# A change to a kernel

A Trainium2 kernel in Tile for eight cores. Each change is traced through the code before it is run; then its result is given, and at the end why.

## The inputs

From the reference program:

~~~python
kernel_name = 'mk_sandwich_d1_jaxref_r4_60825c'
~~~

The reference program's inputs, by name, type and shape, before any split over the cores:

~~~text
L0_attn_hidden_states: bfloat16 [4, 1024, 512]
L0_attn_Wq: bfloat16 [2048, 512]
L0_attn_bq: bfloat16 [2048]
L0_attn_Wk: bfloat16 [512, 512]
L0_attn_bk: bfloat16 [512]
L0_attn_Wv: bfloat16 [512, 512]
L0_attn_bv: bfloat16 [512]
L0_attn_Wo: bfloat16 [512, 2048]
L0_ffn_gate_w: bfloat16 [32, 512]
L0_ffn_bias_corr: bfloat16 [32]
L0_ffn_up_w: bfloat16 [32, 256, 512]
L0_ffn_down_w: bfloat16 [32, 512, 256]
L0_ffn_shared_up_w: bfloat16 [1024, 512]
L0_ffn_shared_down_w: bfloat16 [512, 1024]
~~~

## The kernel

This version passes the check below. Parts that the changes do not touch are left out, as marked.

~~~python
import contextlib
import numpy as np
import concourse.bass as bass
import concourse.tile as tile
from concourse import mybir
from concourse.libnrt import PhysicalAddress, get_dma_mask_from_physical, logical_to_physical_core_id
F = mybir.dt.float32
B = mybir.dt.bfloat16
U32 = mybir.dt.uint32
A = mybir.AluOpType
AF = mybir.ActivationFunctionType
X = mybir.AxisListType.X
PSUM = bass.MemoryType.PSUM
POOL = mybir.EngineType.Pool
GROUPS = [list(range(8))]
PAD = -(2.0 ** 99)
HIT = -(2.0 ** 100)
def input_shard_spec():
    c8 = ("core_a", "core_b", "hbm")
    return {
        "L0_attn_hidden_states": (("core_a", "core_b"), "hbm", None),
        "L0_attn_Wq": (c8, None),
        "L0_attn_Wo": (None, c8),
        "L0_ffn_up_w": (c8, None, None),
        "L0_ffn_down_w": (c8, None, None),
        "L0_ffn_shared_up_w": (c8, None),
        "L0_ffn_shared_down_w": (None, c8),
    }
def _phys(arm, rank):
    return logical_to_physical_core_id(arm.logical - arm.logical % 8 + rank)
def _mask(arm, src, dst):
    return get_dma_mask_from_physical(_phys(arm, src), _phys(arm, dst))
def _send(cc, arm, dst_rank, out_ap, in_ap, sem):
    pa = PhysicalAddress.from_phys(_phys(arm, dst_rank))
    cc.remote_dma(out_ap, in_ap, remote_sem=sem, pid=pa.pnc, routing_id=pa.rid,
                  dma_engine_mask=_mask(arm, arm.logical % 8, dst_rank))
def _constants():
# ... lines 38 to 45 left out
    c["iota"] = np.tile(np.arange(256)[None, :], (128, 1))
    c["row"] = 128 * rt[:, None]
    cb = np.concatenate([np.asarray(v, np.float32) for v in c.values()], 1)
    cols, off = {}, 0
    for k, v in c.items():
        cols[k] = (off, v.shape[1])
# ... lines 52 to 58 left out
        cols[k] = (off, v.shape[1])
        off += v.shape[1]
    return cb, cf, cols
def kernel(tc, ins, outs):
    import ml_dtypes
    nc = tc.nc
    V = nc.vector
# ... lines 66 to 71 left out
    xg = nc.dram_tensor("xg", [4096, 512], B)
    dense = nc.dram_tensor("dense", [4096 + 256, 512], B)
    with contextlib.ExitStack() as st:
        sb = st.enter_context(tc.tile_pool(name="sb", bufs=1))
        wk = st.enter_context(tc.tile_pool(name="wk", bufs=2))
        ps = st.enter_context(tc.tile_pool(name="ps", bufs=1, space=PSUM))
        def trp():
            return ps.tile([128, 8, 128], B, name="tr", tag="mm", bufs=4)
        def mmp(shape):
            return ps.tile(shape, F, name="mm", tag="mm", bufs=4)
        def pair(which):
            return ps.tile([128, 2, 512], F, name="pr" + which, tag="pr" + which)
        def after(dma, ins):
            tc.add_manual_dep(dma.ins, ins.ins.name,
                              mybir.DependencyInfo(mybir.DependencyClass.Sync, mybir.DependencyReason.DATA),
                              reason="the send takes the DMA engines first")
        def transpose8(blocks, dst, eng):
            tp = trp()
            for n, b_ in enumerate(blocks):
                nc.tensor.transpose(tp[:, n, :], b_, ident)
            n = len(blocks)
            if eng == "a":
                nc.scalar.copy(dst, tp[:, 0:n, :])
            else:
                V.tensor_copy(dst, tp[:, 0:n, :])
        nc.scalar.preload_act_table_set("natural_log_exp_and_others")
        x = sb.tile([128, 4, 512], B, name="x")
        cst = sb.tile([128, cb_.shape[1]], B, name="cst")
        csf = sb.tile([128, cf_.shape[1]], F, name="csf")
        early = sb.tile([128, 16384], B, name="early", tag="FIN")
        def part_of(o, cnt, pat=None, **kw):
            ap = early[:, o:o + cnt]
            return ap.rearrange(pat, **kw) if pat else ap
# ... lines 105 to 112 left out
        xT = part_of(14336, 2048, "p (t a f) -> p t a f", t=4, a=4)
        eun = sb.tile([128, 4, 2, 512], B, name="eun", tag="HS")
        edn = sb.tile([128, 4, 4, 256], B, name="edn", tag="YE")
# ... lines 116 to 121 left out
        gwn = sb.tile([32, 512], B, name="gwn")
# ... lines 123 to 125 left out
        brow = sb.tile([2, 1024], B, name="brow")
        nc.gpsimd.memset(brow[:, 0:512], 1.0)
        bqn = sb.tile([16, 128], B, name="bqn")
        gbr = sb.tile([1, 32], B, name="gbr")
# ... lines 130 to 137 left out
        zero = sb.tile([128, 544], B, name="zero")
        nc.gpsimd.memset(zero[:], 0.0)
        def C(name):
            o, n = ccol[name]
            return (csf if name in ("slot", "trash") else cst)[:, o:o + n]
        ident = C("ident")
        iota = C("iota")
        ones = sb.tile([128, 128], B, name="ones")
        V.memset(ones[:], 1.0)
        def const(v, name):
            t_ = sb.tile([128, 1], F, name=name)
            V.memset(t_[:], v)
            return t_
        eps5, eps6, neg1 = const(1e-5, "eps5"), const(1e-6, "eps6"), const(-1.0, "neg1")
        def ln_stats(src, name):
            s6 = wk.tile([128, 6], F, name=name + "6", tag="s6")
            V.bn_stats(s6[:], src)
            mv = wk.tile([128, 2], F, name=name + "mv", tag="mv")
            V.bn_aggr(mv[:], s6[:])
            rs = wk.tile([128, 1], F, name=name + "rs", tag="rs")
            nc.scalar.activation(rs[:], mv[:, 1:2], AF.Ln, bias=eps5[:])
            nc.scalar.activation(rs[:], rs[:], AF.Exp, scale=-0.5)
            return mv, rs
        xn = sb.tile([128, 4, 512], B, name="xn", tag="N")
        def ln1(t):
            mv, rs = ln_stats(x[:, t, :], f"l1{t}")
            V.tensor_scalar(xn[:, t, :], x[:, t, :], mv[:, 0:1], rs[:], A.subtract, A.mult)
            transpose8([xn[:, t, cc * 128:cc * 128 + 128] for cc in range(4)],
                       xnT[:, :, t * 128:t * 128 + 128], "a")
        big = sb.tile([128, 16384], B, name="big", tag="BIG")
        sqT = big[:, 0:8192].rearrange("p (h f) -> p h f", h=16)
        wqT = big[:, 8192:16384].rearrange("p (h c f) -> p h c f", h=16, c=4)
        for t in range(4):
            transpose8([x[:, t, cc * 128:cc * 128 + 128] for cc in range(4)], xT[:, t], "a")
        ln1(0)
        transpose8([wqn[:, h, cc * 128:cc * 128 + 128] for h in range(2) for cc in range(4)],
                   wqs.rearrange("p (h f) -> p h f", f=128), "v")
        wqd = big[:, 8192:16384].rearrange("p (r f) -> p r f", r=8)
        with tc.collective(replica_groups=GROUPS, shared_outs=[wqd], sems=1, stream="wq") as cc_:
            (s0,) = cc_.sems
            inc = cc_.remote_dma_broadcast_einops(wqd, wqs, remote_sem=s0, repeat="R p f -> S p R f")
            wq_sent = cc_.last_trigger
            cc_.wait_inc(s0, inc, acquire=[wqd])
        after(ld(out=eun[:], in_=i["ffn_up_w"].rearrange("e (h p) d -> p e h d", p=128)), wq_sent)
        after(ld(out=edn[:], in_=i["ffn_down_w"].rearrange("e (o p) h -> p e o h", p=128)), wq_sent)
# ... lines 183 to 190 left out
        for cc in range(4):
            nc.tensor.transpose(gwp[:, cc, 0:32], gwn[:, cc * 128:cc * 128 + 128], ident[0:32, 0:32])
        gwT = sb.tile([128, 4, 32], B, name="gwT")
# ... lines 194 to 196 left out
        bvb = sb.tile([128, 4, 128], F, name="bvb")
        nc.scalar.copy(bvb[:].rearrange("p g e -> p (g e)"), bvp[:])
        sk = sb.tile([128, 4, 512], B, name="sk", tag="S")
        vx = sb.tile([128, 4, 4, 129], B, name="vx", tag="T")
        nc.gpsimd.memset(vx[:, :, :, 128:129], 1.0)
        for t in range(4):
# ... lines 203 to 206 left out
            ek = wk.tile([128, 512], B, name="ek", tag="em")
# ... lines 208 to 213 left out
        kvs = sb.tile([128, 516], B, name="kvs")
# ... lines 215 to 224 left out
        kvr = sb.tile([128, 516], B, name="kvr")
        with tc.collective(replica_groups=GROUPS, shared_outs=[kvr[:]], sems=1, stream="kv") as cc_:
            (s0,) = cc_.sems
            for arm in tc.SwitchCoreId([POOL], n=128):
                r_ = arm.logical % 8
                _send(cc_, arm, r_ ^ 1, kvr[:], kvs[:], s0)
                cc_.wait_inc(s0, _mask(arm, r_ ^ 1, r_).bit_count(), acquire=[kvr[:]])
        wst = sb.tile([128, 8, 1152], B, name="wst", tag="WO")
        sst = sb.tile([128, 8, 1024], B, name="sst")
        wos = sb.tile([128, 1152], B, name="wos")
        sos = sb.tile([128, 1024], B, name="sos")
        wonp = sb.tile([128, 2, 4, 128], B, name="wonp")
# ... lines 237 to 252 left out
        with tc.collective(replica_groups=GROUPS, shared_outs=[wst[:]], sems=1, stream="wo") as cc_:
            (s0,) = cc_.sems
            inc = cc_.remote_dma_broadcast_einops(wst[:], wos[:], remote_sem=s0, repeat="R p f -> S p R f")
            cc_.wait_inc(s0, inc, acquire=[wst[:]])
        with tc.collective(replica_groups=GROUPS, shared_outs=[sst[:]], sems=1, stream="sh") as cc_:
            (s0,) = cc_.sems
            inc = cc_.remote_dma_broadcast_einops(sst[:], sos[:], remote_sem=s0, repeat="R p f -> S p R f")
            wo_sent = cc_.last_trigger
            cc_.wait_inc(s0, inc, acquire=[sst[:]])
        dflat = dense[:, :].rearrange("(a b) c -> a (b c)", b=34).rearrange("a (n f) -> a n f", n=32)
        for n in range(4):
            after(ld(out=dflat[:, 8 * n:8 * n + 8, :], in_=zero[:].unsqueeze(1).broadcast_to([128, 8, 544])), wo_sent)
        def woT(h):
            return wst[:, h // 2, (h % 2) * 512:(h % 2) * 512 + 512]
        def wg(h):
            return wst[:, h // 2, 1024 + (h % 2) * 64:1024 + (h % 2) * 64 + 64]
        def suT(hb, cc):
            return sst[:, hb, cc * 128:cc * 128 + 128]
        def sdT(hb):
            return sst[:, hb, 512:1024]
        bqp = trp()
        nc.tensor.transpose(bqp[:, 0, 0:16], bqn[:], ident[0:16, 0:16])
        bq = sb.tile([128, 16], F, name="bq")
        bq1 = sb.tile([128, 16], F, name="bq1")
        V.tensor_copy(bq[:], bqp[:, 0, 0:16])
        V.tensor_scalar(bq1[:], bq[:], 1.0, None, A.add)
        kv = sb.tile([128, 4, 129], B, name="kv")
        ksb = sb.tile([128, 4, 32], B, name="ksb")
        def qhead(h):
            qp = mmp([128, 512])
            for cc in range(4):
                nc.tensor.matmul(qp[:], lhsT=wqT[:, h, cc, :], rhs=xnT[:, cc, :], start=cc == 0, stop=cc == 3)
            eq = wk.tile([128, 512], B, name="eq", tag="eq", bufs=3)
            nc.scalar.activation(eq[:], qp[:], AF.Exp, bias=bq[:, h:h + 1])
            em = wk.tile([128, 512], B, name="em", tag="em")
            V.tensor_scalar(em[:], eq[:], 1.0, None, A.min)
            V.scalar_tensor_tensor(out=sqT[:, h, :], in0=qp[:], scalar=bq1[:, h:h + 1], in1=em[:], op0=A.add, op1=A.max)
        rr = {}
        def norm(j):
            np_ = pair("n")[:, 0, :]
            for q4 in range(4):
                nc.tensor.matmul(np_[32 * q4:32 * q4 + 32, :], lhsT=ksb[:, j // 2, :], rhs=sqT[:, 2 * j + q4 % 2, :],
                                 start=True, stop=True, tile_position=(0, 32 * q4))
            r = rr[j] = wk.tile([128, 512], F, name="r", tag="r")
            nc.scalar.activation(r[:], np_, AF.Ln, bias=eps6[:])
            nc.scalar.activation(r[:], r[:], AF.Exp, scale=-1.0)
        def attend(j):
            ap_ = pair("a")
            for a in range(2):
                for q4 in range(4):
                    c0 = 64 * a + 32 * (q4 // 2)
                    nc.tensor.matmul(ap_[32 * q4:32 * q4 + 32, a, :], lhsT=kv[:, j // 2, c0:c0 + 32], rhs=sqT[:, 2 * j + q4 % 2, :],
                                     start=True, stop=True, tile_position=(0, 32 * q4))
            V.tensor_tensor(sqT[:, 2 * j:2 * j + 2, :], ap_[:], rr[j][:].unsqueeze(1).broadcast_to([128, 2, 512]), A.mult)
        AHEAD = 1
        for j in range(8 + AHEAD + 1):
            if j == AHEAD:
                V.tensor_tensor(kv[:].rearrange("p g e -> p (g e)"), kvs[:], kvr[:], A.add)
                V.tensor_copy(ksb[:], kv[:, :, 128:129].broadcast_to([128, 4, 32]))
            if j < 8:
                qhead(2 * j)
                qhead(2 * j + 1)
            if AHEAD <= j < 8 + AHEAD:
                norm(j - AHEAD)
            if j > AHEAD:
                attend(j - AHEAD - 1)
        gbp = mmp([128, 2, 32])
        nc.tensor.matmul(gbp[:, 0, :], lhsT=ones[0:1, :], rhs=gbr[:], start=True, stop=True)
        for cc in range(4):
            nc.tensor.matmul(gbp[:, 1, :], lhsT=ones[:], rhs=gwT[:, cc, :], start=cc == 0, stop=cc == 3)
        gbg = sb.tile([128, 2, 32], F, name="gbg")
        V.tensor_copy(gbg[:], gbp[:])
        gb, gsum = gbg[:, 0, :], gbg[:, 1, :]
        lxp = mmp([128, 4, 32])
        lx = sb.tile([128, 4, 32], F, name="lx")
        for t in range(4):
            for cc in range(4):
                nc.tensor.matmul(lxp[:, t, :], lhsT=xT[:, t, cc, :], rhs=gwT[:, cc, :], start=cc == 0, stop=cc == 3)
        V.tensor_copy(lx[:], lxp[:])
        x1 = sb.tile([128, 4, 512], F, name="x1")
        x1n = sb.tile([128, 4, 512], B, name="x1n", tag="S")
        x1T = sb.tile([128, 4, 512], B, name="x1T", tag="T")
        mall = sb.tile([128, 32, 4], B, name="mall")
        wall = sb.tile([128, 32, 4], B, name="wall")
        gsp = sb.tile([128, 4, 12], F, name="gsp")
        mkp = sb.tile([128, 4, 36], F, name="mkp")
        m8 = sb.tile([128, 2, 4, 8], F, name="m8")
# ... lines 340 to 342 left out
        scp = sb.tile([128, 4, 33], F, name="scp")
        nc.gpsimd.memset(scp[:, :, 32:33], 1e-20)
        cs = sb.tile([128, 4], F, name="cs")
        xgp = xg[:, :].rearrange("(r t p) c -> t r p c", r=8, t=4)
        zps = {}
        def proj(t):
            zps[t] = pair("na"[t % 2])
            for h in range(16):
                at = sqT[:, h, t * 128:t * 128 + 128]
                nc.tensor.matmul(zps[t][:, 0, :], lhsT=at, rhs=woT(h), start=h == 0, stop=h == 15)
                last = nc.tensor.matmul(zps[t][:, 1, 0:64], lhsT=at, rhs=wg(h), start=h == 0, stop=h == 15)
            return last
        def norms(t):
            zp, lz = zps[t][:, 0, :], zps[t][:, 1, 0:64]
            u = x1[:, t, :]
            st_ = {}
            def stats(src, k):
                s6 = wk.tile([128, 6], F, name=f"s6{k}{t}", tag="s6")
                V.bn_stats(s6[:], src)
                yield
                mv = wk.tile([128, 2], F, name=f"mv{k}{t}", tag="mv" + k)
                V.bn_aggr(mv[:], s6[:])
                rs = wk.tile([128, 1], F, name=f"rs{k}{t}", tag="rs" + k)
                nc.scalar.activation(rs[:], mv[:, 1:2], AF.Ln, bias=eps5[:])
                nc.scalar.activation(rs[:], rs[:], AF.Exp, scale=-0.5)
                st_[k] = mv, rs
                yield
            yield from stats(zp, "a")
            mv, rs = st_["a"]
            V.scalar_tensor_tensor(out=u, in0=zp, scalar=rs[:], in1=x[:, t, :], op0=A.mult, op1=A.add)
            yield
            yield from stats(u, "b")
            mv2, rs2 = st_["b"]
            lg = wk.tile([128, 32], F, name="lg", tag="lg")
            V.scalar_tensor_tensor(out=lg[:], in0=lz[:, 0:32], scalar=rs[:], in1=lx[:, t, :], op0=A.mult, op1=A.add)
            yield
            V.scalar_tensor_tensor(out=lg[:], in0=lz[:, 32:64], scalar=rs[:], in1=lg[:], op0=A.mult, op1=A.add)
            yield
            V.scalar_tensor_tensor(out=lg[:], in0=gsum, scalar=mv2[:, 0:1], in1=lg[:], op0=A.mult, op1=A.subtract)
            nc.scalar.activation(exs[:, t, :], lg[:], AF.Exp, scale=rs2[:])
            yield
            nr = wk.tile([128, 1], F, name="nr", tag="nr")
            V.scalar_tensor_tensor(out=nr[:], in0=mv2[:, 0:1], scalar=-1.0, in1=rs2[:], op0=A.mult, op1=A.mult)
            nc.scalar.activation(x1n[:, t, :], u, AF.Identity, scale=rs2[:], bias=nr[:])
            yield
            V.tensor_tensor(cs[:, t:t + 1], mv[:, 0:1], rs[:], A.mult)
            yield
        def route(t0):
            tt = slice(t0, t0 + 2)
            ex = exs[:, tt, :]
            sc = scp[:, tt, 0:32]
            V.tensor_scalar(ex, ex, 1.0, None, A.add)
            yield
            V.reciprocal(sc, ex)
            yield
            scc = wk.tile([128, 2, 32], F, name="scc", tag="scc")
            V.tensor_tensor(scc[:], sc, gb.unsqueeze(1).broadcast_to([128, 2, 32]), A.add)
            yield
            v4 = scc[:].rearrange("p t (g k) -> p (t g) k", k=4)
            mx = wk.tile([128, 16, 2], F, name="mx", tag="mx")
            sm = wk.tile([128, 16, 2], F, name="sm", tag="sm")
            V.tensor_tensor(mx[:], v4[:, :, 0:2], v4[:, :, 2:4], A.max)
            V.tensor_tensor(sm[:], v4[:, :, 0:2], v4[:, :, 2:4], A.add)
            yield
            ga = wk.tile([128, 16], F, name="ga", tag="ga")
            gm = wk.tile([128, 16], F, name="gm", tag="gm")
            V.tensor_tensor(ga[:], mx[:, :, 0], mx[:, :, 1], A.add)
            V.tensor_tensor(gm[:], sm[:, :, 0], sm[:, :, 1], A.max)
            yield
            V.tensor_tensor(gsp[:, tt, 0:8], ga[:].rearrange("p (t g) -> p t g", g=8), gm[:].rearrange("p (t g) -> p t g", g=8), A.max)
            yield
            for t in (t0, t0 + 1):
                V.max(m8[:, 0, t, :], gsp[:, t, :])
            yield
            V.memset(m8[:, 0, tt, 4:8], PAD)
            yield
            gr = wk.tile([128, 2, 12], F, name="gr", tag="gr")
            for t in (t0, t0 + 1):
                V.match_replace(gr[:, t - t0, :], m8[:, 0, t, :], gsp[:, t, :], HIT)
            yield
            for t in (t0, t0 + 1):
                V.scalar_tensor_tensor(out=mkp[:, t, 0:32].rearrange("p (g k) -> p g k", k=4),
                                       in0=gr[:, t - t0, 0:8].unsqueeze(2).broadcast_to([128, 8, 4]), scalar=HIT,
                                       in1=v4[:, 8 * (t - t0):8 * (t - t0) + 8], op0=A.is_equal, op1=A.mult)
            yield
            for t in (t0, t0 + 1):
                V.max(m8[:, 1, t, :], mkp[:, t, :])
            yield
            V.memset(m8[:, 1, tt, 4:8], PAD)
            yield
            mr = wk.tile([128, 2, 36], F, name="mr", tag="mr")
            for t in (t0, t0 + 1):
                V.match_replace(mr[:, t - t0, :], m8[:, 1, t, :], mkp[:, t, :], HIT)
            yield
            w = wk.tile([128, 2, 33], F, name="w", tag="w")
            ss = wk.tile([128, 2, 2], F, name="ss", tag="ss")
            for t in (t0, t0 + 1):
                V.scalar_tensor_tensor(out=w[:, t - t0, :], in0=mr[:, t - t0, 0:33], scalar=HIT, in1=scp[:, t, :],
                                       op0=A.is_equal, op1=A.mult, accum_out=ss[:, t - t0, 0:1])
            V.tensor_scalar(mall[:, :, tt], mr[:, :, 0:32].rearrange("p t e -> p e t"), HIT, None, A.is_equal)
            yield
            V.reciprocal(ss[:, :, 1], ss[:, :, 0])
            yield
            V.scalar_tensor_tensor(out=wall[:, :, tt].rearrange("p e t -> p t e"), in0=w[:, :, 0:32], scalar=2.5,
                                   in1=ss[:, :, 1:2].broadcast_to([128, 2, 32]), op0=A.mult, op1=A.mult)
            yield
        def together(*gens):
            gens = list(gens)
            while gens:
                for g in list(gens):
                    if next(g, gens) is gens:
                        gens.remove(g)
        def spread(cc_, a):
            inc = cc_.remote_dma_broadcast_einops(xgp[a], x1n[:, a, :], remote_sem=cc_.sems[a], repeat="R p f -> S R p f", exact_deps=True)
            cc_.wait_inc(cc_.sems[a], inc, acquire=[xgp[a]])
        exs = sb.tile([128, 4, 32], F, name="exs")
        euT = sb.tile([128, 4, 2, 4, 128], B, name="euT")
        edT = sb.tile([128, 4, 2, 512], B, name="edT")
        xx = sb.tile([128, 8192], B, name="xx", tag="WO")
        xe = xx[:, 0:4096].rearrange("p (s f) -> p s f", s=8)
        xeT = xx[:, 4096:8192].rearrange("p (e c f) -> p e c f", e=4, c=4)
        hs = sb.tile([128, 8, 512], B, name="hs", tag="HS")
        def blocks(n):
            e = n // 2
            tp = trp()
            if n % 2 == 0:
                src = [eun[:, e, hb, cc * 128:cc * 128 + 128] for hb in range(2) for cc in range(4)]
                dst = euT[:, e, :, :, :].rearrange("p h c f -> p (h c) f")
            else:
                src = [edn[:, e, ob, hb * 128:hb * 128 + 128] for hb in range(2) for ob in range(4)]
                dst = edT[:, e, :, :].rearrange("p h (o f) -> p (h o) f", f=128)
            for k, b_ in enumerate(src):
                nc.tensor.transpose(tp[:, k, :], b_, ident)
            return lambda: nc.scalar.copy(dst, tp[:])
        def share_up(hb):
            up = mmp([128, 512])
            for cc in range(4):
                nc.tensor.matmul(up[:], lhsT=suT(hb, cc), rhs=x1T[:, cc, :], start=cc == 0, stop=cc == 3)
            def done():
                rl = wk.tile([128, 512], B, name="rl2", tag="em")
                nc.scalar.activation(rl[:], up[:], AF.Relu)
                V.scalar_tensor_tensor(out=hs[:, hb, :], in0=up[:], scalar=0.0, in1=rl[:], op0=A.max, op1=A.mult)
            return done
        st.enter_context(tc.manual_schedule(engines={mybir.EngineType.PE, mybir.EngineType.Activation, mybir.EngineType.DVE, POOL}))
        with tc.collective(replica_groups=GROUPS, shared_outs=[xg[:, :]], sems=4, stream="xg") as cc_:
            proj(0)
            proj(1)
            together(norms(0))
            spread(cc_, 0)
            proj(2)
            together(norms(1))
            spread(cc_, 1)
            r01 = route(0)
            for _ in range(7):
                next(r01)
            proj(3)
            together(norms(2), r01)
            spread(cc_, 2)
            cp_ = [blocks(n) for n in range(4)]
            together(norms(3))
            spread(cc_, 3)
        r23 = route(2)
        for n in range(4):
            cp_[n]()
            if n < 2:
                cp_.append(blocks(4 + n))
        together(r23)
        cwp = mmp([128, 2, 128])
        nc.tensor.matmul(cwp[:, 0, :], lhsT=mall[:].rearrange("p e t -> p (e t)"), rhs=C("tri"), start=True, stop=True)
        nc.tensor.matmul(cwp[:, 1, :], lhsT=wall[:].rearrange("p e t -> p (e t)"), rhs=ident, start=True, stop=True)
        cw = sb.tile([128, 2, 128], B, name="cw")
        V.tensor_copy(cw[:], cwp[:])
        win = sb.tile([128, 2, 128], B, name="win")
        with tc.collective(replica_groups=GROUPS, shared_outs=[win[:]], sems=1, stream="wt") as cc_:
            (s0,) = cc_.sems
            inc = cc_.remote_dma_broadcast_einops(win[:].rearrange("p a f -> p (a f)"), cw[:].rearrange("p a f -> p (a f)"), remote_sem=s0,
                                                  rearrange="R (S e t) f -> S (e R t) f", sizes=dict(e=4, t=4))
            cc_.wait_inc(s0, inc, acquire=[win[:]])
        for n in range(4, 6):
            cp_[n]()
        for n in range(6, 8):
            blocks(n)()
        cin, wsl = win[:, 0, :], win[:, 1, :]
        cpp = mmp([128, 2])
        nc.tensor.matmul(cpp[:, 0:1], lhsT=C("pre"), rhs=cin[:, 127:128], start=True, stop=True)
        nc.tensor.matmul(cpp[:, 1:2], lhsT=C("inc"), rhs=cin[:, 127:128], start=True, stop=True)
        cpi = sb.tile([128, 2], F, name="cpi")
        V.tensor_copy(cpi[:], cpp[:])
        oa = sb.tile([128, 256], B, name="oa")
        oh = sb.tile([128, 256], B, name="oh")
        cpb = sb.tile([128, 128], B, name="cpb")
        nc.scalar.activation(cpb[:], ones[:], AF.Copy, scale=cpi[:, 0:1])
        V.tensor_scalar(oa[:], iota, cpi[:, 1:2], None, A.is_ge)
        V.scalar_tensor_tensor(out=oh[:], in0=iota, scalar=cpi[:, 0:1], in1=oa[:], op0=A.is_ge, op1=A.subtract)
        for t in range(4):
            transpose8([x1n[:, t, cc * 128:cc * 128 + 128] for cc in range(4)], x1T[:, :, t * 128:t * 128 + 128], "a")
        il = sb.tile([128, 8], F, name="il")
        gidx = sb.tile([128, 8], U32, name="gidx")
        def ohs(s):
            e, hf = s // 2, s % 2
            return oh[32 * e:32 * e + 32, hf * 128:hf * 128 + 128], slice(32 * e, 32 * e + 32)
        part = sb.tile([128, 4, 8, 512], B, name="part", tag="BIG")
        dv = dense[0:4096, :].rearrange("(s t p) c -> t s p c", s=8, t=4)
        rs_block = contextlib.ExitStack()
        rs = rs_block.enter_context(tc.collective(replica_groups=GROUPS, shared_outs=[part[:]], sems=4, stream="rs"))
        for e in range(4):
            gp = mmp([128, 2, 129])
            for hf in range(2):
                l_, pr = ohs(2 * e + hf)
                tp_ = (pr.start, 0)
                nc.tensor.matmul(gp[:, hf, 0:128], lhsT=l_, rhs=cin[pr, :], start=True, stop=False, tile_position=tp_)
                nc.tensor.matmul(gp[:, hf, 0:128], lhsT=l_, rhs=cpb[pr, :], start=False, stop=True, tile_position=tp_)
                nc.tensor.matmul(gp[:, hf, 128:129], lhsT=l_, rhs=C("row")[pr, :], start=True, stop=True, tile_position=tp_)
            for hf in range(2):
                s = 2 * e + hf
                j1 = wk.tile([128, 128], B, name="j1", tag="j1")
                V.tensor_scalar(j1[:], gp[:, hf, 0:128], C("slot")[:, hf:hf + 1], 0.0, A.is_le, A.add, accum_out=il[:, s:s + 1])
            s2 = slice(2 * e, 2 * e + 2)
            V.tensor_tensor(gidx[:, s2], il[:, s2], gp[:, :, 128], A.add)
            for s in (2 * e, 2 * e + 1):
                nc.gpsimd.indirect_dma_start(out=xe[:, s, :], out_offset=None, in_=xg[:, :],
                                             in_offset=bass.IndirectOffsetOnAxis(ap=gidx[:, s:s + 1], axis=0))
        gqs = [pair("n"), pair("a")]
        def gq(s):
            return gqs[s // 4][:, s // 2 % 2, s % 2 * 128:s % 2 * 128 + 128]
        for s in range(8):
            l_, pr = ohs(s)
            nc.tensor.matmul(gq(s), lhsT=l_, rhs=wsl[pr, :], start=True, stop=True, tile_position=(pr.start, 0))
        sup = [share_up(0), share_up(1)]
        ws = sb.tile([128, 8], F, name="ws")
        inv = sb.tile([128, 8], F, name="inv")
        sidx = sb.tile([128, 8], U32, name="sidx")
        def weights(e):
            for s in (2 * e, 2 * e + 1):
                j2 = wk.tile([128, 128], F, name="j2", tag="j2")
                V.scalar_tensor_tensor(out=j2[:], in0=iota[:, 0:128], scalar=il[:, s:s + 1], in1=gq(s), op0=A.is_equal, op1=A.mult, accum_out=ws[:, s:s + 1])
        ht = sb.tile([128, 4, 2, 256], B, name="ht", tag="N")
        ye = sb.tile([128, 8, 512], B, name="ye", tag="YE")
        def fetch(e):
            for hf in range(2):
                transpose8([xe[:, e * 2 + hf, cc * 128:cc * 128 + 128] for cc in range(4)],
                           xeT[:, e, :, hf * 128:hf * 128 + 128], "va"[hf])
        def up_e(e):
            hp = mmp([128, 2, 256])
            for hb in range(2):
                for cc in range(4):
                    nc.tensor.matmul(hp[:, hb, :], lhsT=euT[:, e, hb, cc, :], rhs=xeT[:, e, cc, :], start=cc == 0, stop=cc == 3)
            rl = wk.tile([128, 2, 256], B, name="rl", tag="em")
            nc.scalar.activation(rl[:], hp[:], AF.Relu)
            V.scalar_tensor_tensor(out=ht[:, e, :, :], in0=hp[:], scalar=0.0, in1=rl[:], op0=A.max, op1=A.mult)
        def down_e(e):
            yp = pair("na"[e % 2])
            first = None
            for hf in range(2):
                s = e * 2 + hf
                for hb in range(2):
                    nc.tensor.matmul(yp[:, hf, :], lhsT=ht[:, e, hb, hf * 128:hf * 128 + 128], rhs=edT[:, e, hb, :], start=hb == 0, stop=hb == 1)
            for hf in range(2):
                s = e * 2 + hf
                if hf:
                    V.tensor_scalar(ye[:, s, :], yp[:, hf, :], ws[:, s:s + 1], None, A.mult)
                else:
                    nc.scalar.activation(ye[:, s, :], yp[:, hf, :], AF.Copy, scale=ws[:, s:s + 1])
                sc_ = nc.gpsimd.indirect_dma_start(out=dense[:, :], out_offset=bass.IndirectOffsetOnAxis(ap=sidx[:, s:s + 1], axis=0),
                                                   in_=ye[:, s, :], in_offset=None, compute_op=A.add)
                if hf:
                    tc.declare_no_dep(sc_.ins, first.ins, reason="the two halves of an expert hold different tokens")
                first = sc_
        for e in range(4):
            weights(e)
        V.tensor_scalar(inv[:], il[:], 128.0, None, A.is_ge)
        V.tensor_tensor(inv[:], inv[:], C("trash"), A.mult)
        V.tensor_tensor(sidx[:], inv[:], gidx[:], A.add)
        sup[0]()
        sup[1]()
        fetch(0)
        sup = share_up(2)
        up_e(0)
        sup()
        fetch(1)
        sup = share_up(3)
        up_e(1)
        sup()
        fetch(2)
        down_e(0)
        up_e(2)
        fetch(3)
        down_e(1)
        up_e(3)
        down_e(2)
        sup = share_up(4)
        down_e(3)
        sup()
        for hb in range(5, 8):
            share_up(hb)()
        sps = []
        def share_down(t):
            sps.append(mmp([128, 512])[:])
            for hb in range(8):
                nc.tensor.matmul(sps[t], lhsT=hs[:, hb, t * 128:t * 128 + 128], rhs=sdT(hb), start=hb == 0, stop=False)
        share_down(0)
        share_down(1)
        for a in range(4):
            inc = rs.remote_dma_broadcast_einops(part[:, a], dv[a], remote_sem=rs.sems[a], rearrange="R S p f -> S p R f")
            rs.wait_inc(rs.sems[a], inc, acquire=[part[:, a]])
        rs_block.close()
        fin = early[:].rearrange("p (r f) -> p r f", r=8)
        ov = out.rearrange("b s c -> (b s) c").rearrange("(r t p) c -> t p r c", t=4, p=128)
        with tc.collective(replica_groups=GROUPS, shared_outs=[fin[:, 1:8, :]], sems=4, stream="out") as cc_:
            for t in range(4):
                if 0 < t < 3:
                    share_down(t + 1)
                sp = sps[t]
                for r_ in range(8):
                    nc.tensor.matmul(sp, lhsT=ident, rhs=part[:, t, r_, :], start=False, stop=r_ == 7)
                mv, rs = ln_stats(sp, f"l4{t}")
                nm = wk.tile([128, 1], F, name="nm", tag="nm")
                V.tensor_tensor(nm[:], mv[:, 0:1], rs[:], A.mult)
                zz = wk.tile([128, 512], F, name="zz", tag="r")
                V.scalar_tensor_tensor(out=zz[:], in0=sp, scalar=rs[:], in1=x1[:, t, :], op0=A.mult, op1=A.add)
                V.scalar_tensor_tensor(out=nm[:], in0=nm[:], scalar=-1.0, in1=cs[:, t:t + 1], op0=A.mult, op1=A.subtract)
                cols = slice(t * 512, t * 512 + 512)
                nc.scalar.activation(fin[:, 0, cols], zz[:], AF.Identity, bias=nm[:])
                for arm in tc.SwitchCoreId([POOL], n=128):
                    r_ = arm.logical % 8
                    if r_:
                        _send(cc_, arm, 0, fin[:, r_, cols], fin[:, 0, cols], cc_.sems[t])
                    else:
                        if t == 0:
                            cc_.wait_entry_barrier(synchronizes=[fin[:, 1:8, :]])
                        cc_.wait_inc(cc_.sems[t], sum(_mask(arm, k, 0).bit_count() for k in range(1, 8)), acquire=[fin[:, 1:8, cols]])
                nc.sync.dma_start(out=ov[t], in_=fin[:, :, cols])
~~~

## The check

Each version is built for the chip and then run in the instruction-level simulator with its race detector on. The run must end, and the outputs must be finite and agree with the reference within bounds. A version can fail by a data race, a semaphore race, a deadlock, NaN or inf, wrong values, a read of memory that it has not written, or a refusal by the build. The simulator fills memory that was never written with NaN and refuses most reads of bytes that still belong to an earlier tile. Tile gives a tile its slot at its first write; tiles of one tag take their slots in the order in which the code first writes them, while other ready work may be reordered; a deadlock over slots is found when the kernel is built.

## Change 1, to the kernel above

~~~diff
--- before.py
+++ after.py
@@ -148,19 +148,21 @@
             t_ = sb.tile([128, 1], F, name=name)
             V.memset(t_[:], v)
             return t_
-        eps5, eps6, neg1 = const(1e-5, "eps5"), const(1e-6, "eps6"), const(-1.0, "neg1")
-        def ln_stats(src, name):
+        eps5, eps6, neg1, one = const(1e-5, "eps5"), const(1e-6, "eps6"), const(-1.0, "neg1"), const(1.0, "one")
+        def ln_stats(src, name, mv=None):
             s6 = wk.tile([128, 6], F, name=name + "6", tag="s6")
             V.bn_stats(s6[:], src)
-            mv = wk.tile([128, 2], F, name=name + "mv", tag="mv")
-            V.bn_aggr(mv[:], s6[:])
+            if mv is None:
+                mv = wk.tile([128, 2], F, name=name + "mv", tag="mv")[:]
+            V.bn_aggr(mv, s6[:])
             rs = wk.tile([128, 1], F, name=name + "rs", tag="rs")
             nc.scalar.activation(rs[:], mv[:, 1:2], AF.Ln, bias=eps5[:])
             nc.scalar.activation(rs[:], rs[:], AF.Exp, scale=-0.5)
             return mv, rs
         xn = sb.tile([128, 4, 512], B, name="xn", tag="N")
+        mvx = sb.tile([128, 4, 2], F, name="mvx")
         def ln1(t):
-            mv, rs = ln_stats(x[:, t, :], f"l1{t}")
+            mv, rs = ln_stats(x[:, t, :], f"l1{t}", mvx[:, t, :])
             V.tensor_scalar(xn[:, t, :], x[:, t, :], mv[:, 0:1], rs[:], A.subtract, A.mult)
             transpose8([xn[:, t, cc * 128:cc * 128 + 128] for cc in range(4)],
                        xnT[:, :, t * 128:t * 128 + 128], "a")
@@ -304,6 +306,30 @@
                     nc.tensor.matmul(ap_[32 * q4:32 * q4 + 32, a, :], lhsT=kv[:, j // 2, c0:c0 + 32], rhs=sqT[:, 2 * j + q4 % 2, :],
                                      start=True, stop=True, tile_position=(0, 32 * q4))
             V.tensor_tensor(sqT[:, 2 * j:2 * j + 2, :], ap_[:], rr[j][:].unsqueeze(1).broadcast_to([128, 2, 512]), A.mult)
+        zps = {}
+        def proj(t, heads=range(16)):
+            if t not in zps:
+                zps[t] = (mmp([128, 512])[:], mmp([128, 64])[:]) if t == 0 else (lambda q: (q[:, 0, :], q[:, 1, 0:64]))(pair("na"[t % 2]))
+            z, lz = zps[t]
+            for h in heads:
+                at = sqT[:, h, t * 128:t * 128 + 128]
+                nc.tensor.matmul(z, lhsT=at, rhs=woT(h), start=h == 0, stop=h == 15)
+                nc.tensor.matmul(lz, lhsT=at, rhs=wg(h), start=h == 0, stop=h == 15)
+        gbg = sb.tile([128, 2, 32], F, name="gbg")
+        gb, ngs = gbg[:, 0, :], gbg[:, 1, :]
+        lx = sb.tile([128, 4, 32], F, name="lx")
+        def gate_terms():
+            gbp = mmp([128, 2, 32])
+            nc.tensor.matmul(gbp[:, 0, :], lhsT=ones[0:1, :], rhs=gbr[:], start=True, stop=True)
+            for cc in range(4):
+                nc.tensor.matmul(gbp[:, 1, :], lhsT=ones[:], rhs=gwT[:, cc, :], start=cc == 0, stop=cc == 3)
+            V.tensor_copy(gb, gbp[:, 0, :])
+            V.tensor_scalar(ngs, gbp[:, 1, :], -1.0, None, A.mult)
+            lxp = mmp([128, 4, 32])
+            for t in range(4):
+                for cc in range(4):
+                    nc.tensor.matmul(lxp[:, t, :], lhsT=xT[:, t, cc, :], rhs=gwT[:, cc, :], start=cc == 0, stop=cc == 3)
+            V.tensor_copy(lx[:], lxp[:])
         AHEAD = 1
         for j in range(8 + AHEAD + 1):
             if j == AHEAD:
@@ -312,23 +338,15 @@
             if j < 8:
                 qhead(2 * j)
                 qhead(2 * j + 1)
+            if j == 8:
+                proj(0, range(0, 6))
+            if j == 9:
+                gate_terms()
+                proj(0, range(6, 14))
             if AHEAD <= j < 8 + AHEAD:
                 norm(j - AHEAD)
             if j > AHEAD:
                 attend(j - AHEAD - 1)
-        gbp = mmp([128, 2, 32])
-        nc.tensor.matmul(gbp[:, 0, :], lhsT=ones[0:1, :], rhs=gbr[:], start=True, stop=True)
-        for cc in range(4):
-            nc.tensor.matmul(gbp[:, 1, :], lhsT=ones[:], rhs=gwT[:, cc, :], start=cc == 0, stop=cc == 3)
-        gbg = sb.tile([128, 2, 32], F, name="gbg")
-        V.tensor_copy(gbg[:], gbp[:])
-        gb, gsum = gbg[:, 0, :], gbg[:, 1, :]
-        lxp = mmp([128, 4, 32])
-        lx = sb.tile([128, 4, 32], F, name="lx")
-        for t in range(4):
-            for cc in range(4):
-                nc.tensor.matmul(lxp[:, t, :], lhsT=xT[:, t, cc, :], rhs=gwT[:, cc, :], start=cc == 0, stop=cc == 3)
-        V.tensor_copy(lx[:], lxp[:])
         x1 = sb.tile([128, 4, 512], F, name="x1")
         x1n = sb.tile([128, 4, 512], B, name="x1n", tag="S")
         x1T = sb.tile([128, 4, 512], B, name="x1T", tag="T")
@@ -344,57 +362,46 @@
         nc.gpsimd.memset(scp[:, :, 32:33], 1e-20)
         cs = sb.tile([128, 4], F, name="cs")
         xgp = xg[:, :].rearrange("(r t p) c -> t r p c", r=8, t=4)
-        zps = {}
-        def proj(t):
-            zps[t] = pair("na"[t % 2])
-            for h in range(16):
-                at = sqT[:, h, t * 128:t * 128 + 128]
-                nc.tensor.matmul(zps[t][:, 0, :], lhsT=at, rhs=woT(h), start=h == 0, stop=h == 15)
-                last = nc.tensor.matmul(zps[t][:, 1, 0:64], lhsT=at, rhs=wg(h), start=h == 0, stop=h == 15)
-            return last
         def norms(t):
-            zp, lz = zps[t][:, 0, :], zps[t][:, 1, 0:64]
+            zp, lz = zps[t]
             u = x1[:, t, :]
-            st_ = {}
-            def stats(src, k):
-                s6 = wk.tile([128, 6], F, name=f"s6{k}{t}", tag="s6")
-                V.bn_stats(s6[:], src)
-                yield
-                mv = wk.tile([128, 2], F, name=f"mv{k}{t}", tag="mv" + k)
-                V.bn_aggr(mv[:], s6[:])
-                rs = wk.tile([128, 1], F, name=f"rs{k}{t}", tag="rs" + k)
-                nc.scalar.activation(rs[:], mv[:, 1:2], AF.Ln, bias=eps5[:])
-                nc.scalar.activation(rs[:], rs[:], AF.Exp, scale=-0.5)
-                st_[k] = mv, rs
-                yield
-            yield from stats(zp, "a")
-            mv, rs = st_["a"]
+            s6 = wk.tile([128, 6], F, name=f"s6{t}", tag="s6")
+            V.bn_stats(s6[:], zp)
+            yield
+            mv = wk.tile([128, 2], F, name=f"mv{t}", tag="mva")
+            V.bn_aggr(mv[:], s6[:])
+            rs = wk.tile([128, 1], F, name=f"rsa{t}", tag="rsa")
+            nc.scalar.activation(rs[:], mv[:, 1:2], AF.Ln, bias=eps5[:])
+            nc.scalar.activation(rs[:], rs[:], AF.Exp, scale=-0.5)
+            yield
             V.scalar_tensor_tensor(out=u, in0=zp, scalar=rs[:], in1=x[:, t, :], op0=A.mult, op1=A.add)
-            yield
-            yield from stats(u, "b")
-            mv2, rs2 = st_["b"]
+            V.tensor_tensor(cs[:, t:t + 1], mv[:, 0:1], rs[:], A.mult)
+            yield
+            nmu = wk.tile([128, 1], F, name="nmu", tag="nmu")
+            V.scalar_tensor_tensor(out=nmu[:], in0=cs[:, t:t + 1], scalar=-1.0, in1=mvx[:, t, 0:1], op0=A.mult, op1=A.subtract)
+            sq = wk.tile([128, 512], B, name="sq", tag="eq", bufs=3)
+            rs2 = wk.tile([128, 1], F, name=f"rsb{t}", tag="rsb")
+            nc.scalar.activation(sq[:], u, AF.Square, bias=nmu[:], accum_out=rs2[:])
+            nc.scalar.activation(rs2[:], rs2[:], AF.Ln, scale=1.0 / 512, bias=eps5[:])
+            nc.scalar.activation(rs2[:], rs2[:], AF.Exp, scale=-0.5)
             lg = wk.tile([128, 32], F, name="lg", tag="lg")
             V.scalar_tensor_tensor(out=lg[:], in0=lz[:, 0:32], scalar=rs[:], in1=lx[:, t, :], op0=A.mult, op1=A.add)
             yield
             V.scalar_tensor_tensor(out=lg[:], in0=lz[:, 32:64], scalar=rs[:], in1=lg[:], op0=A.mult, op1=A.add)
             yield
-            V.scalar_tensor_tensor(out=lg[:], in0=gsum, scalar=mv2[:, 0:1], in1=lg[:], op0=A.mult, op1=A.subtract)
-            nc.scalar.activation(exs[:, t, :], lg[:], AF.Exp, scale=rs2[:])
+            V.scalar_tensor_tensor(out=lg[:], in0=ngs, scalar=nmu[:], in1=lg[:], op0=A.mult, op1=A.subtract)
+            sc = scp[:, t, 0:32]
+            nc.scalar.activation(sc, lg[:], AF.Exp, scale=rs2[:])
+            nc.scalar.activation(sc, sc, AF.Ln, bias=one[:])
+            nc.scalar.activation(sc, sc, AF.Exp, scale=-1.0)
             yield
             nr = wk.tile([128, 1], F, name="nr", tag="nr")
-            V.scalar_tensor_tensor(out=nr[:], in0=mv2[:, 0:1], scalar=-1.0, in1=rs2[:], op0=A.mult, op1=A.mult)
+            V.tensor_tensor(nr[:], nmu[:], rs2[:], A.mult)
             nc.scalar.activation(x1n[:, t, :], u, AF.Identity, scale=rs2[:], bias=nr[:])
-            yield
-            V.tensor_tensor(cs[:, t:t + 1], mv[:, 0:1], rs[:], A.mult)
             yield
         def route(t0):
             tt = slice(t0, t0 + 2)
-            ex = exs[:, tt, :]
             sc = scp[:, tt, 0:32]
-            V.tensor_scalar(ex, ex, 1.0, None, A.add)
-            yield
-            V.reciprocal(sc, ex)
-            yield
             scc = wk.tile([128, 2, 32], F, name="scc", tag="scc")
             V.tensor_tensor(scc[:], sc, gb.unsqueeze(1).broadcast_to([128, 2, 32]), A.add)
             yield
@@ -455,7 +462,6 @@
         def spread(cc_, a):
             inc = cc_.remote_dma_broadcast_einops(xgp[a], x1n[:, a, :], remote_sem=cc_.sems[a], repeat="R p f -> S R p f", exact_deps=True)
             cc_.wait_inc(cc_.sems[a], inc, acquire=[xgp[a]])
-        exs = sb.tile([128, 4, 32], F, name="exs")
         euT = sb.tile([128, 4, 2, 4, 128], B, name="euT")
         edT = sb.tile([128, 4, 2, 512], B, name="edT")
         xx = sb.tile([128, 8192], B, name="xx", tag="WO")
@@ -485,7 +491,7 @@
             return done
         st.enter_context(tc.manual_schedule(engines={mybir.EngineType.PE, mybir.EngineType.Activation, mybir.EngineType.DVE, POOL}))
         with tc.collective(replica_groups=GROUPS, shared_outs=[xg[:, :]], sems=4, stream="xg") as cc_:
-            proj(0)
+            proj(0, range(14, 16))
             proj(1)
             together(norms(0))
             spread(cc_, 0)
@@ -493,7 +499,7 @@
             together(norms(1))
             spread(cc_, 1)
             r01 = route(0)
-            for _ in range(7):
+            for _ in range(6):
                 next(r01)
             proj(3)
             together(norms(2), r01)
@@ -518,10 +524,6 @@
             inc = cc_.remote_dma_broadcast_einops(win[:].rearrange("p a f -> p (a f)"), cw[:].rearrange("p a f -> p (a f)"), remote_sem=s0,
                                                   rearrange="R (S e t) f -> S (e R t) f", sizes=dict(e=4, t=4))
             cc_.wait_inc(s0, inc, acquire=[win[:]])
-        for n in range(4, 6):
-            cp_[n]()
-        for n in range(6, 8):
-            blocks(n)()
         cin, wsl = win[:, 0, :], win[:, 1, :]
         cpp = mmp([128, 2])
         nc.tensor.matmul(cpp[:, 0:1], lhsT=C("pre"), rhs=cin[:, 127:128], start=True, stop=True)
@@ -534,8 +536,8 @@
         nc.scalar.activation(cpb[:], ones[:], AF.Copy, scale=cpi[:, 0:1])
         V.tensor_scalar(oa[:], iota, cpi[:, 1:2], None, A.is_ge)
         V.scalar_tensor_tensor(out=oh[:], in0=iota, scalar=cpi[:, 0:1], in1=oa[:], op0=A.is_ge, op1=A.subtract)
-        for t in range(4):
-            transpose8([x1n[:, t, cc * 128:cc * 128 + 128] for cc in range(4)], x1T[:, :, t * 128:t * 128 + 128], "a")
+        for n in range(4, 6):
+            cp_[n]()
         il = sb.tile([128, 8], F, name="il")
         gidx = sb.tile([128, 8], U32, name="gidx")
         def ohs(s):
@@ -543,8 +545,9 @@
             return oh[32 * e:32 * e + 32, hf * 128:hf * 128 + 128], slice(32 * e, 32 * e + 32)
         part = sb.tile([128, 4, 8, 512], B, name="part", tag="BIG")
         dv = dense[0:4096, :].rearrange("(s t p) c -> t s p c", s=8, t=4)
+        fin = early[:].rearrange("p (r f) -> p r f", r=8)
         rs_block = contextlib.ExitStack()
-        rs = rs_block.enter_context(tc.collective(replica_groups=GROUPS, shared_outs=[part[:]], sems=4, stream="rs"))
+        rs = rs_block.enter_context(tc.collective(replica_groups=GROUPS, shared_outs=[part[:], fin[:, 1:8, :]], sems=8, stream="rs"))
         for e in range(4):
             gp = mmp([128, 2, 129])
             for hf in range(2):
@@ -568,6 +571,10 @@
         for s in range(8):
             l_, pr = ohs(s)
             nc.tensor.matmul(gq(s), lhsT=l_, rhs=wsl[pr, :], start=True, stop=True, tile_position=(pr.start, 0))
+        for n in range(6, 8):
+            blocks(n)()
+        for t in range(4):
+            transpose8([x1n[:, t, cc * 128:cc * 128 + 128] for cc in range(4)], x1T[:, :, t * 128:t * 128 + 128], "a")
         sup = [share_up(0), share_up(1)]
         ws = sb.tile([128, 8], F, name="ws")
         inv = sb.tile([128, 8], F, name="inv")
@@ -613,62 +620,60 @@
         V.tensor_scalar(inv[:], il[:], 128.0, None, A.is_ge)
         V.tensor_tensor(inv[:], inv[:], C("trash"), A.mult)
         V.tensor_tensor(sidx[:], inv[:], gidx[:], A.add)
+        fetch(0)
         sup[0]()
         sup[1]()
-        fetch(0)
         sup = share_up(2)
         up_e(0)
         sup()
         fetch(1)
+        down_e(0)
+        up_e(1)
         sup = share_up(3)
-        up_e(1)
+        fetch(2)
+        down_e(1)
         sup()
-        fetch(2)
-        down_e(0)
         up_e(2)
+        sup = share_up(4)
         fetch(3)
-        down_e(1)
+        down_e(2)
+        sup()
         up_e(3)
-        down_e(2)
-        sup = share_up(4)
+        sup = share_up(5)
         down_e(3)
         sup()
-        for hb in range(5, 8):
+        for hb in range(6, 8):
             share_up(hb)()
         sps = []
         def share_down(t):
             sps.append(mmp([128, 512])[:])
             for hb in range(8):
                 nc.tensor.matmul(sps[t], lhsT=hs[:, hb, t * 128:t * 128 + 128], rhs=sdT(hb), start=hb == 0, stop=False)
-        share_down(0)
-        share_down(1)
+        for t in range(4):
+            share_down(t)
         for a in range(4):
             inc = rs.remote_dma_broadcast_einops(part[:, a], dv[a], remote_sem=rs.sems[a], rearrange="R S p f -> S p R f")
             rs.wait_inc(rs.sems[a], inc, acquire=[part[:, a]])
+        ov = out.rearrange("b s c -> (b s) c").rearrange("(r t p) c -> t p r c", t=4, p=128)
+        for t in range(4):
+            sp = sps[t]
+            for r_ in range(8):
+                nc.tensor.matmul(sp, lhsT=ident, rhs=part[:, t, r_, :], start=False, stop=r_ == 7)
+            mv, rsf = ln_stats(sp, f"l4{t}")
+            nm = wk.tile([128, 1], F, name="nm", tag="nm")
+            V.tensor_tensor(nm[:], mv[:, 0:1], rsf[:], A.mult)
+            zz = wk.tile([128, 512], F, name="zz", tag="r")
+            V.scalar_tensor_tensor(out=zz[:], in0=sp, scalar=rsf[:], in1=x1[:, t, :], op0=A.mult, op1=A.add)
+            V.scalar_tensor_tensor(out=nm[:], in0=nm[:], scalar=-1.0, in1=cs[:, t:t + 1], op0=A.mult, op1=A.subtract)
+            cols = slice(t * 512, t * 512 + 512)
+            nc.scalar.activation(fin[:, 0, cols], zz[:], AF.Identity, bias=nm[:])
+            for arm in tc.SwitchCoreId([POOL], n=128):
+                r_ = arm.logical % 8
+                if r_:
+                    _send(rs, arm, 0, fin[:, r_, cols], fin[:, 0, cols], rs.sems[4 + t])
+                else:
+                    if t == 0:
+                        rs.wait_entry_barrier(synchronizes=[fin[:, 1:8, :]])
+                    rs.wait_inc(rs.sems[4 + t], sum(_mask(arm, k, 0).bit_count() for k in range(1, 8)), acquire=[fin[:, 1:8, cols]])
+            nc.sync.dma_start(out=ov[t], in_=fin[:, :, cols])
         rs_block.close()
-        fin = early[:].rearrange("p (r f) -> p r f", r=8)
-        ov = out.rearrange("b s c -> (b s) c").rearrange("(r t p) c -> t p r c", t=4, p=128)
-        with tc.collective(replica_groups=GROUPS, shared_outs=[fin[:, 1:8, :]], sems=4, stream="out") as cc_:
-            for t in range(4):
-                if 0 < t < 3:
-                    share_down(t + 1)
-                sp = sps[t]
-                for r_ in range(8):
-                    nc.tensor.matmul(sp, lhsT=ident, rhs=part[:, t, r_, :], start=False, stop=r_ == 7)
-                mv, rs = ln_stats(sp, f"l4{t}")
-                nm = wk.tile([128, 1], F, name="nm", tag="nm")
-                V.tensor_tensor(nm[:], mv[:, 0:1], rs[:], A.mult)
-                zz = wk.tile([128, 512], F, name="zz", tag="r")
-                V.scalar_tensor_tensor(out=zz[:], in0=sp, scalar=rs[:], in1=x1[:, t, :], op0=A.mult, op1=A.add)
-                V.scalar_tensor_tensor(out=nm[:], in0=nm[:], scalar=-1.0, in1=cs[:, t:t + 1], op0=A.mult, op1=A.subtract)
-                cols = slice(t * 512, t * 512 + 512)
-                nc.scalar.activation(fin[:, 0, cols], zz[:], AF.Identity, bias=nm[:])
-                for arm in tc.SwitchCoreId([POOL], n=128):
-                    r_ = arm.logical % 8
-                    if r_:
-                        _send(cc_, arm, 0, fin[:, r_, cols], fin[:, 0, cols], cc_.sems[t])
-                    else:
-                        if t == 0:
-                            cc_.wait_entry_barrier(synchronizes=[fin[:, 1:8, :]])
-                        cc_.wait_inc(cc_.sems[t], sum(_mask(arm, k, 0).bit_count() for k in range(1, 8)), acquire=[fin[:, 1:8, cols]])
-                nc.sync.dma_start(out=ov[t], in_=fin[:, :, cols])
~~~

### Trace

1. The hunks in order:
   - a: const `one`; `ln_stats` gains `mv=None`; tile `mvx` [128,4,2] F.
   - b: `proj` moves before the head loop and takes `heads`; t=0 uses two `mm` tiles; `gate_terms` holds gbp and lxp; `gsum` becomes `ngs`.
   - c: loop trips 8 and 9 call `proj(0, ...)` and `gate_terms`.
   - d: `norms` gets the second mean from `cs` and `mvx`, the variance from Square with `accum_out`, and the sigmoid from Exp/Ln/Exp into `scp`; `exs` goes.
   - e: `proj(0, range(14, 16))`; six `next(r01)`.
   - f: blocks 4 to 7 and the x1T transposes move later.
   - g: `rs` shares `fin` too, with 8 semaphores; the "out" collective goes.
   - h: expert and shared-expert order; four `share_down` calls before the broadcasts; the final loop uses `rs.sems[4 + t]`.

2. Hunk a. `mv` is now an AP either way, and `mv[:, 0:1]` slices both forms. `mvx[:, t, :]` is [128,2], as `bn_aggr` wrote before. Only `ln1(0)` is printed; the other calls lie in omitted lines, but `qhead` reads all 512 columns of xnT, whose columns for tile t come from `ln1(t)`. On the printed dataflow all four slots are written before `norms`.

3. Hunks b and c: are heads read before `attend` scales them in place? At j=8 the trips so far ran `attend(0)` to `attend(5)`, so heads 0 to 11 are final; `proj(0, range(0, 6))` reads 0 to 5. At j=9 attend(6) has run, so heads 0 to 13 are final; `range(6, 14)` reads 6 to 13. `attend(7)` then finishes 14 and 15, and the call in the xg block reads them. start falls on h=0 and stop on h=15, once each.

4. PSUM for t=0. `mm` has 4 one-bank slots, prn and pra two banks each, eight in all. z and lz take two `mm` slots from trip 8; gbp and lxp take the other two at trip 9 and are released by their DVE reads. z and lz lie in separate banks, so neither start clears the other's bits. In lxp the four groups run one after another with disjoint columns; a later `first_mm` clears bits, not finished data, as the Trainium skill's PSUM page states. In gbp likewise.

5. Does z's long life cause a slot cycle? No `mm` tile is first written between lxp and `blocks(0)`, and `norms(0)`, which frees z and lz, comes before it and needs none. The pairs: proj(1) takes pra after attend(7), proj(2) takes prn after norm(7), proj(3) takes pra after norms(1). Each earlier reader precedes in the code.

6. Hunk d, algebra. `cs` = mean(zp)·rs is now written before its use. nmu = -cs - mean(x), and u = zp·rs + x, so nmu = -mean(u). Square with bias nmu sums (u-mean)²; Ln with scale 1/512 and eps5, then Exp with -0.5, gives rs2. `ngs`·nmu = gsum·mean, so lg keeps its sign, and `scp` = exp(-ln(1+exp(-l))) is the sigmoid. nr = nmu·rs2 matches the old product.

7. Hunk d, legality. The ScalarE page gives ACTIVATE an accumulator output, and the table page says it works with pointer bias. `sq` is bf16, but the sum goes to fp32 rs2. `sq` takes tag "eq" with the same shape and bufs=3, after the last `qhead` use, and nothing reads it. Does rs2 need clearing? The sum is built in the engine's accumulator and given as an output; whether this form adds to earlier destination bytes the Trainium skill does not say. That remains a small risk. The DVE instructions have at most one PSUM tensor input: zp with x, lz with lx, or lz with lg.

8. Neighbours in `norms`: rs2 is written by ACT, read by ACT, then by DVE for nr; Tile tracks tile accesses. `scp[:, t, 0:32]` is written for t=0 and 1 before `route(0)` is advanced, since `together(norms(1))` drains. The first two yields of `route` went, so six `next` calls now end at the PAD memset on m8, a step beyond the old stop after `V.max`. No operand of those six steps belongs to norms(2). `route(2)` follows norms(3).

9. Hunk f. Blocks 0 to 3 fill four `mm` slots; cp_[0] frees one for blocks(4), cp_[1] one for blocks(5), and cp_[2] and cp_[3] free two. With 4 and 5 held, cwp and cpp fit those two. The ACT copies cp_[4] and cp_[5] now follow cpb, which waits on cpp only, so there is no cycle. The gp tiles then have slots. eun and edn are last read by blocks(6) and blocks(7); `hs` (tag HS) is first written at `sup[0]()` and `ye` (tag YE) in `down_e(0)`, both later. x1T is filled before `share_up(0)`.

10. Hunk h, slots. share_up(0), share_up(1) and the two transposes of fetch(0) make four, then the closures release. Afterwards at most one share_up tile is open beside fetch or hp tiles: three at the peak. The hb values are 0 to 7 once each. gq's pairs are fully read by `weights` before `down_e(0)` and `down_e(1)` reuse them. At the end four sps fill the four slots and no other `mm` tile follows; separate banks keep the open groups apart.

11. Hunk g: can a peer write `fin` while rank 0 still reads `early`? The last printed reader is lxp's matmul on xT, before the `rs` entry, and `fin[:, 1:8, :]` stands in `shared_outs`. The entry handshake therefore covers it. `fin` now exists before that use. The sems are 0 to 3 for part and 4 to 7 for the final sends, disjoint; each final wait counts seven senders' mask bits on its own semaphore. `rs` is no longer overwritten by the statistics, which are named `rsf`; the inner `rs` in `norms` is local.

12. Is `rs.wait_entry_barrier` on rank 0 a second consumption of one barrier? Every rank has already broadcast in `rs`. If the call clears or counts something, rank 0 could stall; if it is a threshold wait, it passes at once. The printed lines do not show the inside. In xg four broadcasts share a single collective entry, though an explicit call after them is not shown. No fault can be derived here.

13. Space: exs (512 bytes) goes while mvx, one, nmu and small tiles come; growth is trivial. No remaining printed line reads `exs`, `gsum` or `mv2`.

14. Weighing: no certain fault appears. The riskiest new access is the peers' write to `fin` under the earlier entry of `rs`, closed by `shared_outs=[part[:], fin[:, 1:8, :]]` after the last read of xT. The open points are the repeated entry barrier and Square's accumulator. The forecast is a pass.

Verdict before the run: it passes the check (chance of passing: 72 in 100).

### Result

The version passed the check.

## Why change 1 passed

A near version failed with a semaphore race:

~~~text
concourse.bass_interp.WorkerRaceCondition: Worker process crashed during simulation: 1 (exit code 1)
Worker 1 raised bass_rust.SemaphoreRace: core 5 (I-1887) increments semaphore 102:collective_1_88 from 32 to 40 and is ordered neither after PE (I-5996)'s wait for it >= 32 nor after core 6 (I-1854) (incremented it to 18), core 5 (I-1854) (incremented it to 20), core 0 (I-1854) (incremented it to 22), core 1 (I-1854) (incremented it to 24), core 7 (I-1854) (incremented it to 26), core 4 (I-1854) (incremented it to 28), core 2 (I-1854) (incremented it to 30), core 3 (I-1854) (incremented it to 32), which that wait counted: on hardware it may land first and be what that wait saw instead.
~~~

From that version to this one:

~~~diff
--- before.py
+++ after.py
@@ -671,9 +671,9 @@
                 r_ = arm.logical % 8
                 if r_:
-                    _send(rs, arm, 0, fin[:, r_, cols], fin[:, 0, cols], rs.sems[t])
+                    _send(rs, arm, 0, fin[:, r_, cols], fin[:, 0, cols], rs.sems[4 + t])
                 else:
                     if t == 0:
                         rs.wait_entry_barrier(synchronizes=[fin[:, 1:8, :]])
-                    rs.wait_inc(rs.sems[t], sum(_mask(arm, k, 0).bit_count() for k in range(1, 8)), acquire=[fin[:, 1:8, cols]])
+                    rs.wait_inc(rs.sems[4 + t], sum(_mask(arm, k, 0).bit_count() for k in range(1, 8)), acquire=[fin[:, 1:8, cols]])
             nc.sync.dma_start(out=ov[t], in_=fin[:, :, cols])
         rs_block.close()
~~~

The change could most easily have broken where the "out" collective is folded into `rs`. The part broadcasts use `rs.sems[a]` for a = 0 to 3, and the final sends now run in the same collective. The line that keeps them apart is `_send(rs, arm, 0, fin[:, r_, cols], fin[:, 0, cols], rs.sems[4 + t])`, with `rs.wait_inc(rs.sems[4 + t], ...)` and `sems=8`.

The near version used `rs.sems[t]` in both lines. Its message lists eight increments of 2, one from each core's I-1854, which take semaphore 102 from 16 to 32: the 16 counts of one broadcast, on top of 16 that were there before. PE's wait for >= 32 is that of the matmuls that read `part[:, t, r_, :]`, the only readers of the acquired `part`. Core 5 (I-1887) then raises the count from 32 to 40. It adds 8 where a broadcast sender adds 2, so it is a `_send`, and moving the final sends to `rs.sems[4 + t]` is all that the repair does. Nothing orders that send after core 0's PE wait or after the increments that this wait counted, so on hardware it could stand in for a broadcast increment that has not landed.

The deciding rule comes from the message: a remote increment that an earlier wait on the same semaphore could count by mistake must be ordered after that wait or after the increments which that wait is meant to count. In the kernel before the change the final sends had `cc_.sems[t]` of a separate "out" collective. The peers' early writes to `fin` are covered by `shared_outs=[part[:], fin[:, 1:8, :]]`, which names the buffer at the entry of `rs`, after the last printed read of `xT`.

The trace in hindsight. The forecast was right. Step 11 decided it: "The sems are 0 to 3 for part and 4 to 7 for the final sends, disjoint".



The pass settles, for the simulator, step 12's doubt about `wait_entry_barrier` and step 7's about the Square accumulator; both rested on behaviour that the printed lines do not show. Step 2 rested partly on left-out `ln1` calls.

To carry over. When two collectives are merged into one, check that every send which peers may issue early counts on a semaphore that no earlier wait in that collective uses, or is ordered after that wait or after the increments that the wait counted, and that its destination stands in `shared_outs` after the buffer's last old read.
